# A change to a kernel

A Trainium2 kernel in raw Bass. Each change is traced through the code before it is run; then its result is given, and at the end why.

## The inputs

From the reference program:

~~~python
kernel_name = 'mk_macaron_d1_jaxref_r8_615368'
_drawn_inputs = setup_inputs
def setup_inputs(seed: int=0):
    np.random.seed(seed)
    _w = jnp.asarray
    def _L0_attn_setup():
        import jax, jax.numpy as jnp
        import numpy as np
        EPS = 1e-05
        NUM_HEADS = 16
        FEATURE_DIM = 16
        CHUNK = 64
        def _phi(x):
            f = x.shape[-1]
            return (x[..., :, None] * x[..., None, :]).reshape(*x.shape[:-1], f * f)
        key = jax.random.key(seed)
        ks = jax.random.split(key, 5)
        b, l, d = (4, 256, 128)
        h, f = (NUM_HEADS, FEATURE_DIM)
        hd = d // h
        scale = 0.02
        return {'hidden_states': jax.random.normal(ks[0], (b, l, d), jnp.float32), 'Wq': jax.random.normal(ks[1], (d, h * f), jnp.float32) * scale, 'Wk': jax.random.normal(ks[2], (d, h * f), jnp.float32) * scale, 'Wv': jax.random.normal(ks[3], (d, h * hd), jnp.float32) * scale, 'Wo': jax.random.normal(ks[4], (h * hd, d), jnp.float32) * scale}
    _L0_attn_in = _L0_attn_setup()
    def _L0_ffn_setup():
        import jax, jax.numpy as jnp
        import numpy as np
        K = 2
        CAP_FACTOR = 1.25
        key = jax.random.key(seed)
        ks = jax.random.split(key, 6)
        B, T, C, H, E = (8, 256, 128, 512, 8)
        return {'x': jax.random.normal(ks[0], (B, T, C), dtype=jnp.float32), 'Wr': jax.random.normal(ks[1], (C, E), dtype=jnp.float32) * 0.02, 'W1': jax.random.normal(ks[2], (E, C, H), dtype=jnp.float32) * 0.02, 'b1': jax.random.normal(ks[3], (E, H), dtype=jnp.float32) * 0.02, 'W2': jax.random.normal(ks[4], (E, H, C), dtype=jnp.float32) * 0.02, 'b2': jax.random.normal(ks[5], (E, C), dtype=jnp.float32) * 0.02}
    _L0_ffn_in = _L0_ffn_setup()
    _d = {'L0_attn_hidden_states': _L0_attn_in['hidden_states'], 'L0_attn_Wq': _L0_attn_in['Wq'], 'L0_attn_Wk': _L0_attn_in['Wk'], 'L0_attn_Wv': _L0_attn_in['Wv'], 'L0_attn_Wo': _L0_attn_in['Wo'], 'L0_ffn_Wr': _L0_ffn_in['Wr'], 'L0_ffn_W1': _L0_ffn_in['W1'], 'L0_ffn_b1': _L0_ffn_in['b1'], 'L0_ffn_W2': _L0_ffn_in['W2'], 'L0_ffn_b2': _L0_ffn_in['b2']}
    _x0 = _d['L0_attn_hidden_states']
    _d['L0_attn_hidden_states'] = jax.random.normal(jax.random.fold_in(jax.random.key(seed), 1), (8, 256, 128), dtype=_x0.dtype)
    del _x0
    return _d
def setup_inputs(seed=0):
    import zlib
    import numpy as np
    out = dict(_drawn_inputs(seed))
    spreads = {}
    factors = {'L0_attn_Wq': 6.404,
     'L0_attn_Wk': 6.228,
     'L0_attn_Wv': 4.762,
     'L0_attn_Wo': 4.704,
     'L0_ffn_Wr': 4.659,
     'L0_ffn_W1': 5.232,
     'L0_ffn_b1': 8.0,
     'L0_ffn_W2': 4.298,
     'L0_ffn_b2': 8.0}
    for name, (base, spread) in spreads.items():
        noise = np.random.default_rng([zlib.crc32(name.encode()), seed]).standard_normal(out[name].shape)
        drawn = base * np.exp(spread * noise) if base else spread * noise
        out[name] = jnp.asarray(drawn.astype(out[name].dtype))
    for name, factor in factors.items():
        out[name] = (out[name] * factor).astype(out[name].dtype)
    return out
~~~

## The kernel

This version passes the check below. Parts that the changes do not touch are left out, as marked.

~~~python
import concourse.bass as bass
from concourse import mybir
from contextlib import ExitStack
P = 128
B, T, C = 8, 256, 128
E, HID, K_TOP = 8, 512, 2
CAP = int(T / E * 1.25)
HEADS, F, HD = 16, 16, C // 16
TT = T // P
NT = B * TT
GB = 4
NG = B // GB
GT = GB * TT
SLOTS = E * CAP
KT = 3
SP_ = KT * P
GS = GB * CAP
HC = HID // P
NP = B // 2
PT = 2 * T
PTT = 2 * TT
LN_RING = 4
VW = 32
W1_RING = 7
WARM_UP = 24
LN_EPS = 1e-5
DEN_EPS = 1e-5
BIG = 1e30
HEAD_ORDER = [0, 2, 4, 6, 1, 3, 5, 7, 8, 10, 12, 14, 9, 11, 13, 15]
HALF = HEADS // 2
ROWS = 4 * F
LOADS = 6
A_RING = 6
ON_SCALAR = {("dph", 0, 0), ("dph", 0, 1), ("dph", 1, 0), ("dph", 1, 1), ("dpl", 0, 0), ("dpl", 1, 0),
             ("ot", 1, 0), ("v", 1), ("v", 2), ("v", 3), ("v", 6), ("v", 7),
             ("xe", 0), ("xe", 1), ("xe", 3), ("xe", 4), ("xe", 5)}
SPLIT_BEHIND = {("nm", 0, 1): 1, ("c2", 0, 0): 2, ("ps", 0, 0): 1, ("up", 0, 0, 0): 1, ("up", 0, 0, 1): 1,
                ("up", 0, 0, 2): 1, ("up", 0, 0, 3): 1}
MISC = ("wc", "rx", "rl", "bt", "xt", "lg", "ps", "ot", "pw", "dph", "dpl", "yt", "cb", "qk", "v", "ox", "oT", "wo")
def weave(main, *sides):
    behind = [[] for _ in main]
    for start, every, stages in sides:
        for j, stage in enumerate(stages):
            behind[min(int(start + j * every), len(main) - 1)].append(stage)
    out = []
    for entry, extra in zip(main, behind):
        out += entry + extra
    return out
def stage_order():
    def norm(which, pair):
        return [("ln1", which, pair), ("lnx", which, pair), ("ln2", which, pair)]
    def choose(l, g):
        return [("lg", l, g, 1), ("c1", l, g), ("c2", l, g), ("ps", l, g)]
    def spread(l, g):
        return [("sm", l, g), ("pw", l, g)] + [("ot", l, g, i) for i in range(GB)]
    def dispatch(l, g):
        return [(kind, l, g, i) for i in range(GB) for kind in ("dph", "dpl")]
    def combine(l, g):
        cb = [("cb", l, g, i) for i in range(GB)]
        if (l, g) == (1, NG - 1):
            return [("yt", l, g, 1), ("yt", l, g, 2), ("yl", l, g, 1), ("yt", l, g, 3), ("ca", l, g),
                    ("yl", l, g, 2), ("yl", l, g, 3)] + cb
        return [("yt", l, g, 1), ("yt", l, g, 2), ("yl", l, g, 1), ("yl", l, g, 2)] + cb
    def weigh(l, g):
        return [("yt", l, g, 0), ("yl", l, g, 0)]
    def heads(p):
        return [("qk", p, w, c) for w in range(2) for c in range(2)]
    def experts(l, g):
        main = [[("up", l, g, 0)]]
        for e in range(E):
            if e + 1 < E:
                main.append([("up", l, g, e + 1)])
            main.append([("down", l, g, e)])
        return main
    order = [("wc",), ("rx", 0), ("ln1", 0, 0), ("rx", 1), ("ln1", 0, 1), ("warm", 6, 0), ("rl", 0), ("nm", 0, 0),
             ("rl", 1), ("nm", 0, 1), ("warm", 30, 1), ("bt",)]
    c, d = choose(0, 0), dispatch(0, 0)
    order += c[1:3] + [("warm", 10, 2), c[3], ("warm", 8, 3)] + weave([[x] for x in d], (4, 1, norm(0, 2)))
    order += weave(experts(0, 0), (.5, .5, norm(0, 3)), (0, 1, [("xt", 0, 2), ("lg", 0, 1, 0)]), (3.5, 1, [("xt", 0, 3)]),
                   (4.5, 1, choose(0, 1)), (4.5, 2, [("ex", 0, 0), ("ex", 0, 1), ("sq", 0)]),
                   (11, 1, spread(0, 0)[:1]), (8, 1, dispatch(0, 1)), (12, 1, spread(0, 0)[1:4]),
                   (22, 0, [("yt", 0, 0, 0), ("ot", 0, 0, 2), ("yl", 0, 0, 0), ("ot", 0, 0, 3)]))
# ... lines 83 to 112 left out
    order += weave(experts(1, 1), (0, 1.5, combine(1, 0)), (3.5, 1, spread(1, 1)), (13, 1.5, weigh(1, 1)))
    order += combine(1, 1)
    return order
def macaron_program(nc, x_in, wq_in, wk_in, wv_in, wo_in, wr_in, w1_in, b1_in, w2_in, b2_in, out):
    f32, f16, i32 = mybir.dt.float32, mybir.dt.float16, mybir.dt.int32
    ALU, ACT, AX = mybir.AluOpType, mybir.ActivationFunctionType, mybir.AxisListType
    ORDER = stage_order()
    nth, seen, count_of = {}, {}, {}
    item = {}
    for s in ORDER:
        nth[s] = seen.get(s[0], 0)
        count_of[s] = dict(seen)
        seen[s[0]] = nth[s] + 1
        if s[0] in MISC:
            item[s] = len(item)
    def before(stage, kind):
        return count_of[stage].get(kind, 0)
    ctx = ExitStack()
    with ctx:
        def sb(name, shape, dt=f32):
            return ctx.enter_context(nc.sbuf_tensor(name, shape, dt))
        def sem(name):
            return ctx.enter_context(nc.semaphore(name))
# ... lines 136 to 149 left out
        lg = sb("lg", [P, GT, E])
# ... lines 151 to 165 left out
        xe = sb("xe", [P, 2, 2, E, GS], f16)
        hid = sb("hid", [P, 2, HC, GS])
# ... lines 168 to 171 left out
        w1 = sb("w1", [P, 2, E, HID], f16)
        w2 = sb("w2", [P, E, HC, C])
        biasT = sb("biasT", [P, E * HC + E])
        wsm = sb("wsm", [P, 2, 8 + 3 * 256 - 128], f16)
        wo = sb("wo", [P, C])
        qk16 = sb("qk16", [P, 2, 2, 2, 2, T], f16)
        stack = sb("stack", [P, 2, 2, HALF, T], f16)
        amat = sb("amat", [P, A_RING, 2, T + P])
        wsml = amat[:, 0, :, :].rearrange("p h c -> p (h c)")[:, 0:648]
        w1s = amat[:, 1:6, :, :].rearrange("p s h c -> p (s h c)")[:, 0:W1_RING * HID].rearrange("p (s c) -> p s c", c=HID)
        vst = sb("vst", [P, 4, TT, HEADS // 2, 2 * VW])
        xy = sb("xy", [P, 2, 2, T])
# ... lines 184 to 186 left out
        oT = sb("oT", [P, T])
        eps = sb("eps", [P, 1])
        warm = sb("warm", [P, 1])
# ... lines 190 to 195 left out
        iota_i = cand[:, :, :].rearrange("p t e -> p (t e)")[:, 0:CAP].bitcast(i32)
        rank_i = rest[:, 0, :].bitcast(i32)
        psS = ctx.enter_context(nc.psum_tensor("psS", [P, 4, 512], f32))
        psY = ctx.enter_context(nc.psum_tensor("psY", [P, 2, 512], f32))
        psM = ctx.enter_context(nc.psum_tensor("psM", [P, 2, 512], f32))
        scr = nc.dram_tensor("qk_parts", [NP, 2, 2, 2, 2, P, T], f16, kind="Internal").ap()
        x_loaded = [sem(f"x_loaded{c}") for c in range(4)]
        wr_loaded, wqkv_loaded = sem("wr_loaded"), sem("wqkv_loaded")
        bias_loaded = sem("bias_loaded")
        w1_loaded = [sem(f"w1_loaded{c}") for c in range(E)]
# ... lines 206 to 208 left out
        zeros_made = sem("zeros_made")
        wsm_hi, wsm_split = sem("wsm_hi"), sem("wsm_split")
        w1_hi, w1_split = sem("w1_hi"), sem("w1_split")
        bank_ready = [sem(f"bank_ready{c}") for c in range(2)]
        bank_taken = [sem(f"bank_taken{c}") for c in range(2)]
        var_ready, std_ready, x_split = sem("var_ready"), sem("std_ready"), sem("x_split")
        mean_made = sem("mean_made")
        nm_ready, first_hi, first_split = sem("nm_ready"), sem("first_hi"), sem("first_split")
# ... lines 217 to 219 left out
        h_ready, h_taken = sem("h_ready"), sem("h_taken")
        y_ready, y_taken = sem("y_ready"), sem("y_taken")
        yh_ready, yl_ready = sem("yh_ready"), sem("yl_ready")
        qk_hi = sem("qk_hi")
        qk_stored = [sem(f"qk_stored{c}") for c in range(4)]
        stack_loaded = [sem(f"stack_loaded{c}") for c in range(2)]
        s_ready, s_taken, a_ready = sem("s_ready"), sem("s_taken"), sem("a_ready")
        av_done, xy_taken = sem("av_done"), sem("xy_taken")
        dve_step, pool_step, act_step = sem("dve_step"), sem("pool_step"), sem("act_step")
        stored = sem("stored")
        units = [(l, g) for l in range(2) for g in range(NG)]
        def wait_ready(eng, stage):
            k = item[stage]
            eng.wait_ge(bank_ready[k % 2], k // 2 + 1)
        def wait_taken(eng, stage):
            k = item[stage]
            eng.wait_ge(bank_taken[k % 2], k // 2 + 1)
        def by_scalar(stage):
            return (stage[:2] if stage[0] in ("v", "xe") else stage[:3]) in ON_SCALAR
        def move(eng, dst, src):
            if eng is nc.scalar:
                return eng.activation(dst, src, ACT.Copy)
            return eng.tensor_copy(dst, src)
        def move_out(eng, s):
# ... lines 244 to 268 left out
            elif kind == "xe":
                _, b, half = s
                if b >= 2:
                    wait_ready(eng, ("ox", b - 2))
                eng.wait_ge(av_done, 4 * b + 2 * half + 2)
                move(eng, xy[:, b % 2, half, :], psY[:, half, 0:T]).then_inc(xy_taken, 1)
        def last_unit(stage):
            return stage[0] == "cb" and stage[1:3] == units[-1]
        def weighted(stage):
            _, l, g, k = stage
            if (l, g) == units[-1] and k >= KT - 1:
                half = k - (KT - 1)
                return KT - 1, slice(half * GB // 2, (half + 1) * GB // 2)
            return k, slice(0, GB)
        def weighted_in(stage):
            k, rows = weighted(stage)
            w = (rows.stop - rows.start) * P
            return (yp[:, nth[stage] % 2, 0:w].rearrange("p (b c) -> p b c", c=C),
                    y16[:, 0, rows, k * P:(k + 1) * P], y16[:, 1, rows, k * P:(k + 1) * P])
        def bank(stage):
            return psS[:, stage[3], :] if last_unit(stage) else psM[:, item[stage] % 2, :]
        def bank16(stage):
            return bank(stage).bitcast(f16)
        def taken(stage):
            return bank_taken[item[stage] % 2]
        def token_parts(which, p):
            if which == 1:
                return xa[:, :, :, :], xTa[:, :, :, :]
            q = slice(PTT * (p % 2), PTT * (p % 2 + 1))
            return xf[:, p // 2, :, q, :], xTf[:, :, q, :]
        def parity(l, g):
            return (l * NG + g) % 2
        WR, WQ, WV = slice(0, 8), (8, 264), 520
        def by_half(row, w, j):
            return row[:, WQ[w] + j * P:WQ[w] + (j + 1) * P].rearrange("p (f a c) -> p f a c", f=F, c=2)
        def from_heads(w, j):
            return wsml[:, WQ[w]:WQ[w] + 256].rearrange("p (a j c f) -> p j f a c", j=2, c=2, f=F)[:, j]
        def in_half(pair):
            return 4 * (pair // 4) + 2 * (pair % 2) + (pair % 4) // 2
        block = ctx.enter_context(nc.Block())
        @block.sync
        def _(sp):
            def load_x(c):
                sp.dma_start(x[:, 4 * c:4 * c + 4, :],
                             x_in[2 * c:2 * c + 2].rearrange("b (t p) c -> p (b t) c", p=P)).then_inc(x_loaded[c], 16)
            load_x(0)
            load_x(1)
            sp.dma_start(bias_rows[0:E * HC], b1_in.rearrange("e (h c) -> (e h) c", c=P)).then_inc(bias_loaded, 16)
            sp.dma_start(bias_rows[E * HC:], b2_in).then_inc(bias_loaded, 16)
            for e in range(E):
                if e >= W1_RING:
                    sp.wait_ge(w1_split, e - W1_RING + 1)
                sp.dma_start(w1s[:, e % W1_RING, :], w1_in[e]).then_inc(w1_loaded[e], 16)
                sp.dma_start(w2[:, e, :, :], w2_in[e].rearrange("(h p) c -> p h c", p=P)).then_inc(w2_loaded[e], 16)
                if e in (1, 2):
                    load_x(e + 1)
                elif e == 4:
                    sp.dma_start(wsml[:, 8:264], wq_in).then_inc(wqkv_loaded, 16)
                    sp.dma_start(wsml[:, 264:520], wk_in).then_inc(wqkv_loaded, 16)
                    sp.dma_start(wsml[:, 520:648], wv_in).then_inc(wqkv_loaded, 16)
                    sp.dma_start(wo[:, :], wo_in).then_inc(wo_loaded, 16)
            n_stored = 0
            for s in ORDER:
                if s[0] == "qk":
                    _, p, w, c = s
                    wait_taken(sp, s)
                    sp.dma_start(scr[p, w, c].rearrange("b a r t -> r (b a) t"),
                                 qk16[:, w, c, :, :, :]).then_inc(qk_stored[2 * w + c], 16)
                elif s[0] == "ld":
                    b = s[1]
                    p = b // 2
                    for c in range(4):
                        sp.wait_ge(qk_stored[c], 16 * (p + 1))
                    if b >= 2:
                        sp.wait_ge(s_ready, (b - 1) * HEADS // 2)
                    for j in range(2):
                        row = ROWS * j
                        q, k = scr[p, 0, j, b % 2], scr[p, 1, j, b % 2]
                        q = q.rearrange("a (f h) t -> (a f) (h t)", f=F).unsqueeze(1).broadcast_to([2 * F, 2, HALF * T])
                        k = k.rearrange("a (f h) t -> f a (h t)", f=F)
                        sp.dma_start(stack[row:row + ROWS, b % 2, 0, :, :], q).then_inc(stack_loaded[b % 2], 16)
                        for part in range(2):
                            r = row + 2 * F * part
                            sp.dma_start(stack[r:r + 2 * F, b % 2, 1, :, :], k).then_inc(stack_loaded[b % 2], 16)
                elif s[0] == "cb" and s[1] == 1:
                    _, _, g, i = s
                    wait_taken(sp, s)
                    b = g * GB + i
                    sp.dma_start(out[b].rearrange("(t p) c -> p t c", p=P),
                                 x[:, TT * b:TT * b + TT, :]).then_inc(stored, 16)
                    n_stored += 1
            sp.wait_ge(stored, 16 * n_stored)
        @block.gpsimd
        def _(pool):
            steps = [0]
            def link(ins):
                steps[0] += 1
                ins.then_inc(pool_step, 1)
                pool.wait_ge(pool_step, steps[0])
            pool.memset(eps[:, :], LN_EPS).then_inc(eps_made, 1)
            pool.memset(ident16[:, :], 0.0)
            pool.memset(ones16[:, :], 1.0).then_inc(ones_made, 1)
            pool.iota(iota_i, pattern=[[1, CAP]], base=1, channel_multiplier=0)
            pool.iota(rank_i, pattern=[[-1, E]], base=E, channel_multiplier=0)
            link(pool.memset(ident[:, :], 0.0))
            pool.memset(mean[:, :], 1.0 / P).then_inc(mean_made, 1)
            pool.affine_select(out=ident16[:, :], in_=ident16[:, :], pattern=[[-1, P]], compare_op=ALU.not_equal,
                               fill=1.0, base=0, channel_multiplier=1)
            pool.affine_select(out=ident[:, :], in_=ident[:, :], pattern=[[-1, P]], compare_op=ALU.not_equal,
                               fill=1.0, base=0, channel_multiplier=1)
            pool.affine_select(out=upper16[:, :], in_=ones16[:, :], pattern=[[1, P]], compare_op=ALU.is_gt,
                               fill=0.0, base=0, channel_multiplier=-1)
            pool.tensor_copy(iota[:, :], iota_i)
            pool.tensor_copy(rank[:, :], rank_i).then_inc(consts_made, 1)
            pool.memset(oh[:, :, :, SLOTS:], 0.0)
            pm = pmask[:, :].rearrange("p (b k a e) -> p b k a e", b=GB, k=KT, a=2)
            link(pool.memset(pmask[:, :], 1.0))
            link(pool.affine_select(out=pm, in_=pm, pattern=[[0, GB], [P, KT], [0, 2], [-CAP, E]],
                                    compare_op=ALU.is_ge, fill=0.0, base=0, channel_multiplier=1))
            last = pool.affine_select(out=pm, in_=pm, pattern=[[0, GB], [-P, KT], [0, 2], [CAP, E]],
                                      compare_op=ALU.is_gt, fill=0.0, base=CAP, channel_multiplier=-1)
            last.then_inc(consts_made, 1)
            pool.memset(yT[:, :, :, SLOTS:], 0.0).then_inc(zeros_made, 1)
            link(pool.memset(vst[:, :, :, :, :], 0.0))
            pool.memset(vst[:, :, :, :, 2 * HD:2 * HD + 1], 1.0)
            pool.memset(vst[:, :, :, :, VW + 2 * HD + 1:VW + 2 * HD + 2], 1.0).then_inc(zeros_made, 1)
            for p in range(2):
                pool.wait_ge(first_hi, p + 1)
                parts = token_parts(0, p)[0]
                pool.tensor_tensor(parts[:, 1], xn[:, p], parts[:, 0], ALU.subtract).then_inc(first_split, 1)
            pool.wait_ge(wsm_hi, 1)
            pool.tensor_tensor(wsm[:, 1, WR], wsml[:, WR], wsm[:, 0, WR], ALU.subtract).then_inc(wsm_split, 1)
            for e in range(E):
                if e == 2:
                    pool.wait_ge(oh_ready, GB)
                pool.wait_ge(w1_hi, e + 1)
                pool.tensor_tensor(w1[:, 1, e, :], w1s[:, e % W1_RING, :], w1[:, 0, e, :], ALU.subtract).then_inc(w1_split, 1)
            pool.wait_ge(wsm_hi, 2)
            for w in range(2):
                for j in range(2):
                    pool.tensor_tensor(by_half(wsm[:, 1, :], w, j), from_heads(w, j), by_half(wsm[:, 0, :], w, j), ALU.subtract)
            pool.tensor_tensor(wsm[:, 1, WV:], wsml[:, WV:], wsm[:, 0, WV:], ALU.subtract).then_inc(wsm_split, 1)
            for s in ORDER:
                if s[0] == "sc":
                    n = nth[s]
                    pool.wait_ge(s_taken, n + 1)
                    d = amat[:, n % A_RING, :, 0:2 * P].rearrange("p h (c t) -> p h c t", t=P)
                    pool.affine_select(out=d, in_=d, pattern=[[0, 2], [0, 2], [1, P]], compare_op=ALU.is_ge,
                                       fill=0.0, base=0, channel_multiplier=-1).then_inc(a_ready, 1)
        @block.scalar
        def _(act):
            act.dma_start(wsml[:, WR], wr_in).then_inc(wr_loaded, 16)
            act.wait_ge(eps_made, 1)
            act.activation(warm[:, :], eps[:, :], ACT.Sqrt)
            def split_w1(e):
                act.wait_ge(w1_loaded[e], 16)
                act.activation(w1[:, 0, e, :], w1s[:, e % W1_RING, :], ACT.Copy).then_inc(w1_hi, 1)
            n_w1 = 0
            for s in ORDER:
                kind = s[0]
                n = nth[s]
                if kind == "ln1":
# ... lines 431 to 459 left out
                elif kind == "up":
# ... lines 461 to 465 left out
                    for c in range(HC):
                        if c % 2 == 0:
                            act.wait_ge(h_ready, 2 * n + c // 2 + 1)
                        ins = act.activation(hid[:, n % 2, c, :], psS[:, 2 * (n % 2) + c // 2, (c % 2) * GS:(c % 2 + 1) * GS],
                                             ACT.Relu, bias=biasT[:, e * HC + c:e * HC + c + 1])
                    ins.then_inc(h_taken, 1)
                elif kind == "down":
                    _, l, g, e = s
                    if n == 0:
                        act.wait_ge(zeros_made, 1)
                    act.wait_ge(y_ready, n + 1)
                    act.activation(yT[:, parity(l, g), :, e * CAP:(e + 1) * CAP],
                                   psY[:, n % 2, 0:GS].rearrange("p (b c) -> p b c", b=GB), ACT.Identity,
                                   bias=biasT[:, E * HC + e:E * HC + e + 1]).then_inc(y_taken, 1)
                elif kind == "yt":
                    _, l, g, k = s
# ... lines 482 to 493 left out
                elif kind == "sc":
                    act.wait_ge(s_ready, n + 1)
                    if n >= A_RING:
                        act.wait_ge(av_done, (n - A_RING) // 2 + 1)
                    act.activation(amat[:, n % A_RING, :, :], psS[:, 2 * (n % 2):2 * (n % 2) + 2, 0:T + P], ACT.Square)\
                        .then_inc(s_taken, 1)
                elif kind == "oT":
                    wait_ready(act, s)
                    act.activation(oT[:, :], bank(s)[:, 0:T], ACT.Copy).then_inc(taken(s), 1)
                if s == ("bt",):
                    act.wait_ge(wr_loaded, 16)
                    act.activation(wsm[:, 0, WR], wsml[:, WR], ACT.Copy).then_inc(wsm_hi, 1)
                for _ in range(SPLIT_BEHIND.get(s, 0)):
                    split_w1(n_w1)
                    n_w1 += 1
                if s == ("up", 0, 0, 1):
                    act.wait_ge(wqkv_loaded, 48)
                    for w in range(2):
                        for j in range(2):
                            act.activation(by_half(wsm[:, 0, :], w, j), from_heads(w, j), ACT.Copy)
                    act.activation(wsm[:, 0, WV:], wsml[:, WV:], ACT.Copy).then_inc(wsm_hi, 1)
            assert n_w1 == E
        @block.vector
        def _(dve):
            steps = [0]
            def link(ins):
                steps[0] += 1
                ins.then_inc(dve_step, 1)
                dve.wait_ge(dve_step, steps[0])
            def over_experts(t):
                return t[:, :].unsqueeze(2).broadcast_to([P, GT, E])
            ranks = rank[:, :].unsqueeze(1).broadcast_to([P, GT, E])
            dve.wait_ge(consts_made, 1)
            for s in ORDER:
                kind = s[0]
                n = nth[s]
                if kind == "wc":
# ... lines 531 to 643 left out
                elif kind == "pw":
                    _, l, g = s
                    if n == 0:
                        dve.wait_ge(consts_made, 2)
                    wait_ready(dve, s)
                    pm = yp[:, 0, 0:GB * KT * 2 * E]
                    if before(s, "yt"):
                        dve.wait_ge(yl_ready, before(s, "yt"))
                    dve.tensor_tensor(pm, bank(s)[:, 0:GB * KT * 2 * E], pmask[:, :], ALU.mult).then_inc(taken(s), 1)
                    wait_taken(dve, s)
                    link(dve.tensor_reduce(pslot[:, parity(l, g), :], pm.rearrange("p (s a) -> p s a", a=2 * E), AX.X, ALU.add))
# ... lines 655 to 696 left out
        def _(pe):
            mm = pe.matmul
            def take_bank(stage):
                k = item[stage]
                if k >= 2:
                    pe.wait_ge(bank_taken[k % 2], k // 2)
            def three(dst, lhs, rhs):
                mm(dst, lhs(0), rhs(0), start=True, stop=False)
                mm(dst, lhs(0), rhs(1), start=False, stop=False)
                return mm(dst, lhs(1), rhs(0), start=False, stop=True)
# ... lines 707 to 715 left out
            def keep_warm(count):
                for _ in range(count):
                    mm(psS[:, 0, 0:P], ones16[:, :], ones16[:, :], start=True, stop=True)
            keep_warm(WARM_UP)
            pe.wait_ge(consts_made, 1)
            for s in ORDER:
                kind = s[0]
                n = nth[s]
                if kind in MISC:
                    if not last_unit(s):
                        take_bank(s)
                    m = bank(s)
                last = None
                if kind == "warm":
# ... lines 730 to 799 left out
                elif kind == "up":
# ... lines 801 to 805 left out
                            wait_taken(pe, ("dpl", l, g, i))
                    if n < E:
                        pe.wait_ge(w1_split, e + 1)
                    if n >= 2:
                        pe.wait_ge(h_taken, n - 1)
                    if before(s, "sc"):
                        pe.wait_ge(s_taken, before(s, "sc"))
                    for c in range(HC):
                        dst = psS[:, 2 * (n % 2) + c // 2, (c % 2) * GS:(c % 2 + 1) * GS]
                        ins = three(dst, lambda a: w1[:, a, e, c * P:(c + 1) * P], lambda a: xe[:, u, a, e, :])
                        if c % 2:
                            ins.then_inc(h_ready, 1)
                elif kind == "down":
                    _, l, g, e = s
                    pe.wait_ge(h_taken, n + 1)
                    if n < E:
                        pe.wait_ge(w2_loaded[e], 16)
                    if n >= 2:
                        pe.wait_ge(y_taken, n - 1)
                    if before(s, "xe"):
                        pe.wait_ge(xy_taken, before(s, "xe"))
                    for c in range(HC):
                        ins = mm(psY[:, n % 2, 0:GS], w2[:, e, c, :], hid[:, n % 2, c, :], start=(c == 0), stop=(c == HC - 1))
                    ins.then_inc(y_ready, 1)
                elif kind == "yt":
                    _, l, g, k = s
# ... lines 832 to 836 left out
                        last = pe.transpose(m[:, j * P:(j + 1) * P], yT[:, parity(l, g), i, k * P:(k + 1) * P], ident[:, :])
                elif kind == "ca":
                    pe.wait_ge(yl_ready, nth[("yl",) + s[1:3] + (1,)] + 1)
                    pe.wait_ge(h_taken, before(s, "up"))
                    u = parity(*s[1:3])
                    for i in range(GB):
                        wait_taken(pe, ("ot",) + s[1:3] + (i,))
# ... lines 844 to 866 left out
                elif kind == "sc":
                    _, b, pair = s
                    if pair == 0:
                        pe.wait_ge(stack_loaded[b % 2], LOADS * 16 * (b // 2 + 1))
                    if n >= 2:
                        pe.wait_ge(s_taken, n - 1)
                    else:
                        pe.wait_ge(h_taken, before(s, "up"))
                    h = in_half(pair)
                    for st in range(TT):
                        for j in range(2):
                            rows = slice(ROWS * j, ROWS * (j + 1))
                            d = psS[:, 2 * (n % 2) + j, :]
                            q, k = stack[rows, b % 2, 0, h, :], stack[rows, b % 2, 1, h, :]
                            if st == 0:
                                mm(d[:, P:P + T], k[:, 0:P], q, start=True, stop=True)
# ... lines 883 to 885 left out
                elif kind == "av":
                    _, b, q = s
                    half = q // 2
                    if q == 0:
                        wait_taken(pe, ("v", b))
                    pe.wait_ge(a_ready, 2 * n + 2)
                    if q % 2 == 0:
                        if b:
                            pe.wait_ge(xy_taken, 2 * (b - 1) + half + 1)
                        else:
                            pe.wait_ge(y_taken, before(s, "down"))
                    for st in range(TT):
                        for j in range(4):
                            h = HEAD_ORDER[4 * q + j]
                            col = VW * ((h % 8) // 2)
                            a = amat[:, (2 * n + j // 2) % A_RING, j % 2, :]
                            v = vst[:, b % 4, st, h // 2, VW * (h % 2):VW * (h % 2) + VW]
                            if st == 0:
                                mm(psY[col:col + VW, half, 0:T], v, a[:, P:P + T], start=(q % 2 == 0), stop=False)
                            else:
                                ins = mm(psY[col:col + VW, half, P:T], v, a[:, 0:P], start=False, stop=(q % 2 == 1))
                    ins.then_inc(av_done, 1)
                elif kind == "ox":
                    b = s[1]
                    pe.wait_ge(xy_taken, 2 * b + 2)
                    for t in range(TT):
                        for half in range(2):
                            o = (2 * t + half) * P
# ... lines 914 to 922 left out
                    for t in range(TT):
                        last = mm(m[:, t * P:(t + 1) * P], oT[:, t * P:(t + 1) * P], wo[:, :], start=True, stop=True)
                if kind in MISC:
                    last.then_inc(bank_ready[item[s] % 2], 1)
INPUTS = ["L0_attn_hidden_states", "L0_attn_Wq", "L0_attn_Wk", "L0_attn_Wv", "L0_attn_Wo",
          "L0_ffn_Wr", "L0_ffn_W1", "L0_ffn_b1", "L0_ffn_W2", "L0_ffn_b2"]
def kernel(**inputs):
    import numpy as np
    import concourse.bacc as bacc
    from concourse.bass_utils import run_bass_kernel_spmd
    nc = bacc.Bacc("TRN2", target_bir_lowering=False, num_devices=1)
    arrays, args = {}, []
    for name in INPUTS:
        a = np.ascontiguousarray(inputs[name])
        arrays[f"in_{name}"] = a
        args.append(nc.dram_tensor(f"in_{name}", a.shape, mybir.dt.from_np(a.dtype), kind="ExternalInput").ap())
    args.append(nc.dram_tensor("out", (B, T, C), mybir.dt.float32, kind="ExternalOutput").ap())
    macaron_program(nc, *args)
    return run_bass_kernel_spmd(nc, [arrays], core_ids=[0]).results[0]["out"]
~~~

## The check

Each version is built for the chip and then run in the instruction-level simulator with its race detector on. The run must end, and the outputs must be finite and agree with the reference within bounds. A version can fail by a data race, a semaphore race, a deadlock, NaN or inf, wrong values, a read of memory that it has not written, or a refusal by the build. The simulator fills memory that was never written with NaN and refuses most reads of bytes that still belong to an earlier tile.

## Change 1, to the kernel above

~~~diff
--- before.py
+++ after.py
@@ -31,11 +31,10 @@
 ROWS = 4 * F
 LOADS = 6
 A_RING = 6
+BANKS = 4
 ON_SCALAR = {("dph", 0, 0), ("dph", 0, 1), ("dph", 1, 0), ("dph", 1, 1), ("dpl", 0, 0), ("dpl", 1, 0),
              ("ot", 1, 0), ("v", 1), ("v", 2), ("v", 3), ("v", 6), ("v", 7),
              ("xe", 0), ("xe", 1), ("xe", 3), ("xe", 4), ("xe", 5)}
-SPLIT_BEHIND = {("nm", 0, 1): 1, ("c2", 0, 0): 2, ("ps", 0, 0): 1, ("up", 0, 0, 0): 1, ("up", 0, 0, 1): 1,
-                ("up", 0, 0, 2): 1, ("up", 0, 0, 3): 1}
 MISC = ("wc", "rx", "rl", "bt", "xt", "lg", "ps", "ot", "pw", "dph", "dpl", "yt", "cb", "qk", "v", "ox", "oT", "wo")
 def weave(main, *sides):
     behind = [[] for _ in main]
@@ -73,10 +72,10 @@
             main.append([("down", l, g, e)])
         return main
     order = [("wc",), ("rx", 0), ("ln1", 0, 0), ("rx", 1), ("ln1", 0, 1), ("warm", 6, 0), ("rl", 0), ("nm", 0, 0),
-             ("rl", 1), ("nm", 0, 1), ("warm", 30, 1), ("bt",)]
+             ("rl", 1), ("nm", 0, 1), ("w1", 0), ("warm", 30, 1), ("bt",), ("wr",)]
     c, d = choose(0, 0), dispatch(0, 0)
-    order += c[1:3] + [("warm", 10, 2), c[3], ("warm", 8, 3)] + weave([[x] for x in d], (4, 1, norm(0, 2)))
-    order += weave(experts(0, 0), (.5, .5, norm(0, 3)), (0, 1, [("xt", 0, 2), ("lg", 0, 1, 0)]), (3.5, 1, [("xt", 0, 3)]),
+    order += c[1:3] + [("w1", 1), ("w1", 2), ("warm", 10, 2), c[3], ("w1", 3), ("warm", 8, 3)] + weave([[x] for x in d], (4, 1, norm(0, 2)))
+    order += weave(experts(0, 0), (0, 0, [("w1", 4)]), (1, 2, [("w1", 5), ("w1", 6), ("w1", 7)]), (1, 0, [("wqkv",)]), (.5, .5, norm(0, 3)), (0, 1, [("xt", 0, 2), ("lg", 0, 1, 0)]), (3.5, 1, [("xt", 0, 3)]),
                    (4.5, 1, choose(0, 1)), (4.5, 2, [("ex", 0, 0), ("ex", 0, 1), ("sq", 0)]),
                    (11, 1, spread(0, 0)[:1]), (8, 1, dispatch(0, 1)), (12, 1, spread(0, 0)[1:4]),
                    (22, 0, [("yt", 0, 0, 0), ("ot", 0, 0, 2), ("yl", 0, 0, 0), ("ot", 0, 0, 3)]))
@@ -113,20 +112,55 @@
     order += weave(experts(1, 1), (0, 1.5, combine(1, 0)), (3.5, 1, spread(1, 1)), (13, 1.5, weigh(1, 1)))
     order += combine(1, 1)
     return order
+ON_ACT = ("wr", "w1", "wqkv", "ln1", "nm", "ex", "sq", "rx", "bt", "up", "down", "yt", "qk", "sc", "oT")
+ON_DVE = ("wc", "rl", "nm", "ln1", "lnx", "ln2", "xt", "lg", "c1", "c2", "sm", "ps", "pw", "yt", "yl", "cb", "qk", "ox", "wo")
+MOVED = ("ot", "dph", "dpl", "v", "xe")
+NOT_ON_PE = ("wr", "w1", "wqkv", "ln1", "nm", "lnx", "ln2", "c1", "c2", "sm", "ex", "sq", "yl", "xe", "ld")
+def by_scalar(stage):
+    return (stage[:2] if stage[0] in ("v", "xe") else stage[:3]) in ON_SCALAR
+def stage_orders():
+    order = stage_order()
+    on_pe = [s for s in order if s[0] not in NOT_ON_PE]
+    on_act = [s for s in order if s[0] in ON_ACT or s[0] in MOVED and by_scalar(s)]
+    on_dve = [s for s in order if s[0] in ON_DVE or s[0] in MOVED and not by_scalar(s)]
+    on_sp = [s for s in order if s[0] in ("qk", "ld") or s[0] == "cb" and s[1] == 1]
+    return on_pe, on_act, on_dve, on_sp
+def share_banks(on_pe):
+    free = list(range(BANKS))
+    last, count = {}, {}
+    bank_of, prior, use = {}, {}, {}
+    for s in on_pe:
+        if s[0] == "av" and s[2] % 2:
+            bank_of[s] = bank_of[("av", s[1], s[2] - 1)]
+            free.append(bank_of[s])
+        elif s[0] in MISC + ("down", "av"):
+            if s[0] == "cb" and s[1:3] == (1, NG - 1):
+                b = BANKS + s[3]
+            else:
+                b = free.pop(0)
+                prior[s] = last.get(b)
+                last[b] = s
+                if s[0] != "av":
+                    free.append(b)
+            bank_of[s] = b
+            if s[0] in MISC:
+                use[s] = count.get(b, 0)
+                count[b] = use[s] + 1
+    return bank_of, prior, use
 def macaron_program(nc, x_in, wq_in, wk_in, wv_in, wo_in, wr_in, w1_in, b1_in, w2_in, b2_in, out):
     f32, f16, i32 = mybir.dt.float32, mybir.dt.float16, mybir.dt.int32
     ALU, ACT, AX = mybir.AluOpType, mybir.ActivationFunctionType, mybir.AxisListType
-    ORDER = stage_order()
-    nth, seen, count_of = {}, {}, {}
-    item = {}
-    for s in ORDER:
-        nth[s] = seen.get(s[0], 0)
-        count_of[s] = dict(seen)
-        seen[s[0]] = nth[s] + 1
-        if s[0] in MISC:
-            item[s] = len(item)
-    def before(stage, kind):
-        return count_of[stage].get(kind, 0)
+    PE_ORDER, ACT_ORDER, DVE_ORDER, SP_ORDER = stage_orders()
+    nth = {}
+    for on_engine in (PE_ORDER, ACT_ORDER, DVE_ORDER, SP_ORDER):
+        seen = {}
+        for s in on_engine:
+            place = nth.setdefault(s, seen.get(s[0], 0))
+            seen[s[0]] = place + 1
+    bank_of, prior, use = share_banks(PE_ORDER)
+    wide = [s for s in PE_ORDER if s[0] in ("up", "sc")]
+    def before(on_engine, stage, kind):
+        return sum(s[0] == kind for s in on_engine[:on_engine.index(stage)])
     ctx = ExitStack()
     with ctx:
         def sb(name, shape, dt=f32):
@@ -196,8 +230,7 @@
         iota_i = cand[:, :, :].rearrange("p t e -> p (t e)")[:, 0:CAP].bitcast(i32)
         rank_i = rest[:, 0, :].bitcast(i32)
         psS = ctx.enter_context(nc.psum_tensor("psS", [P, 4, 512], f32))
-        psY = ctx.enter_context(nc.psum_tensor("psY", [P, 2, 512], f32))
-        psM = ctx.enter_context(nc.psum_tensor("psM", [P, 2, 512], f32))
+        psB = ctx.enter_context(nc.psum_tensor("psB", [P, BANKS, 512], f32))
         scr = nc.dram_tensor("qk_parts", [NP, 2, 2, 2, 2, P, T], f16, kind="Internal").ap()
         x_loaded = [sem(f"x_loaded{c}") for c in range(4)]
         wr_loaded, wqkv_loaded = sem("wr_loaded"), sem("wqkv_loaded")
@@ -209,8 +242,8 @@
         zeros_made = sem("zeros_made")
         wsm_hi, wsm_split = sem("wsm_hi"), sem("wsm_split")
         w1_hi, w1_split = sem("w1_hi"), sem("w1_split")
-        bank_ready = [sem(f"bank_ready{c}") for c in range(2)]
-        bank_taken = [sem(f"bank_taken{c}") for c in range(2)]
+        bank_ready = [sem(f"bank_ready{c}") for c in range(BANKS + GB)]
+        bank_taken = [sem(f"bank_taken{c}") for c in range(BANKS + GB)]
         var_ready, std_ready, x_split = sem("var_ready"), sem("std_ready"), sem("x_split")
         mean_made = sem("mean_made")
         nm_ready, first_hi, first_split = sem("nm_ready"), sem("first_hi"), sem("first_split")
@@ -224,18 +257,21 @@
         qk_stored = [sem(f"qk_stored{c}") for c in range(4)]
         stack_loaded = [sem(f"stack_loaded{c}") for c in range(2)]
         s_ready, s_taken, a_ready = sem("s_ready"), sem("s_taken"), sem("a_ready")
-        av_done, xy_taken = sem("av_done"), sem("xy_taken")
+        av_done = sem("av_done")
+        xy_taken = [sem(f"xy_taken{c}") for c in range(2)]
         dve_step, pool_step, act_step = sem("dve_step"), sem("pool_step"), sem("act_step")
         stored = sem("stored")
         units = [(l, g) for l in range(2) for g in range(NG)]
         def wait_ready(eng, stage):
-            k = item[stage]
-            eng.wait_ge(bank_ready[k % 2], k // 2 + 1)
+            eng.wait_ge(bank_ready[bank_of[stage]], use[stage] + 1)
         def wait_taken(eng, stage):
-            k = item[stage]
-            eng.wait_ge(bank_taken[k % 2], k // 2 + 1)
-        def by_scalar(stage):
-            return (stage[:2] if stage[0] in ("v", "xe") else stage[:3]) in ON_SCALAR
+            eng.wait_ge(bank_taken[bank_of[stage]], use[stage] + 1)
+        def wide_slot(stage):
+            return 2 * (wide.index(stage) % 2)
+        def half_taken(stage):
+            return xy_taken[int(by_scalar(stage))]
+        def half_bank(b, half):
+            return bank_of[("av", b, 2 * half)]
         def move(eng, dst, src):
             if eng is nc.scalar:
                 return eng.activation(dst, src, ACT.Copy)
@@ -271,7 +307,7 @@
                 if b >= 2:
                     wait_ready(eng, ("ox", b - 2))
                 eng.wait_ge(av_done, 4 * b + 2 * half + 2)
-                move(eng, xy[:, b % 2, half, :], psY[:, half, 0:T]).then_inc(xy_taken, 1)
+                move(eng, xy[:, b % 2, half, :], psB[:, half_bank(b, half), 0:T]).then_inc(half_taken(s), 1)
         def last_unit(stage):
             return stage[0] == "cb" and stage[1:3] == units[-1]
         def weighted(stage):
@@ -286,11 +322,11 @@
             return (yp[:, nth[stage] % 2, 0:w].rearrange("p (b c) -> p b c", c=C),
                     y16[:, 0, rows, k * P:(k + 1) * P], y16[:, 1, rows, k * P:(k + 1) * P])
         def bank(stage):
-            return psS[:, stage[3], :] if last_unit(stage) else psM[:, item[stage] % 2, :]
+            return psS[:, stage[3], :] if last_unit(stage) else psB[:, bank_of[stage], :]
         def bank16(stage):
             return bank(stage).bitcast(f16)
         def taken(stage):
-            return bank_taken[item[stage] % 2]
+            return bank_taken[bank_of[stage]]
         def token_parts(which, p):
             if which == 1:
                 return xa[:, :, :, :], xTa[:, :, :, :]
@@ -328,7 +364,7 @@
                     sp.dma_start(wsml[:, 520:648], wv_in).then_inc(wqkv_loaded, 16)
                     sp.dma_start(wo[:, :], wo_in).then_inc(wo_loaded, 16)
             n_stored = 0
-            for s in ORDER:
+            for s in SP_ORDER:
                 if s[0] == "qk":
                     _, p, w, c = s
                     wait_taken(sp, s)
@@ -408,7 +444,7 @@
                 for j in range(2):
                     pool.tensor_tensor(by_half(wsm[:, 1, :], w, j), from_heads(w, j), by_half(wsm[:, 0, :], w, j), ALU.subtract)
             pool.tensor_tensor(wsm[:, 1, WV:], wsml[:, WV:], wsm[:, 0, WV:], ALU.subtract).then_inc(wsm_split, 1)
-            for s in ORDER:
+            for s in PE_ORDER:
                 if s[0] == "sc":
                     n = nth[s]
                     pool.wait_ge(s_taken, n + 1)
@@ -420,11 +456,7 @@
             act.dma_start(wsml[:, WR], wr_in).then_inc(wr_loaded, 16)
             act.wait_ge(eps_made, 1)
             act.activation(warm[:, :], eps[:, :], ACT.Sqrt)
-            def split_w1(e):
-                act.wait_ge(w1_loaded[e], 16)
-                act.activation(w1[:, 0, e, :], w1s[:, e % W1_RING, :], ACT.Copy).then_inc(w1_hi, 1)
-            n_w1 = 0
-            for s in ORDER:
+            for s in ACT_ORDER:
                 kind = s[0]
                 n = nth[s]
                 if kind == "ln1":
@@ -466,7 +498,7 @@
                     for c in range(HC):
                         if c % 2 == 0:
                             act.wait_ge(h_ready, 2 * n + c // 2 + 1)
-                        ins = act.activation(hid[:, n % 2, c, :], psS[:, 2 * (n % 2) + c // 2, (c % 2) * GS:(c % 2 + 1) * GS],
+                        ins = act.activation(hid[:, n % 2, c, :], psS[:, wide_slot(s) + c // 2, (c % 2) * GS:(c % 2 + 1) * GS],
                                              ACT.Relu, bias=biasT[:, e * HC + c:e * HC + c + 1])
                     ins.then_inc(h_taken, 1)
                 elif kind == "down":
@@ -475,7 +507,7 @@
                         act.wait_ge(zeros_made, 1)
                     act.wait_ge(y_ready, n + 1)
                     act.activation(yT[:, parity(l, g), :, e * CAP:(e + 1) * CAP],
-                                   psY[:, n % 2, 0:GS].rearrange("p (b c) -> p b c", b=GB), ACT.Identity,
+                                   bank(s)[:, 0:GS].rearrange("p (b c) -> p b c", b=GB), ACT.Identity,
                                    bias=biasT[:, E * HC + e:E * HC + e + 1]).then_inc(y_taken, 1)
                 elif kind == "yt":
                     _, l, g, k = s
@@ -495,24 +527,24 @@
                     act.wait_ge(s_ready, n + 1)
                     if n >= A_RING:
                         act.wait_ge(av_done, (n - A_RING) // 2 + 1)
-                    act.activation(amat[:, n % A_RING, :, :], psS[:, 2 * (n % 2):2 * (n % 2) + 2, 0:T + P], ACT.Square)\
+                    act.activation(amat[:, n % A_RING, :, :], psS[:, wide_slot(s):wide_slot(s) + 2, 0:T + P], ACT.Square)\
                         .then_inc(s_taken, 1)
                 elif kind == "oT":
                     wait_ready(act, s)
                     act.activation(oT[:, :], bank(s)[:, 0:T], ACT.Copy).then_inc(taken(s), 1)
-                if s == ("bt",):
+                elif kind == "wr":
                     act.wait_ge(wr_loaded, 16)
                     act.activation(wsm[:, 0, WR], wsml[:, WR], ACT.Copy).then_inc(wsm_hi, 1)
-                for _ in range(SPLIT_BEHIND.get(s, 0)):
-                    split_w1(n_w1)
-                    n_w1 += 1
-                if s == ("up", 0, 0, 1):
+                elif kind == "w1":
+                    e = s[1]
+                    act.wait_ge(w1_loaded[e], 16)
+                    act.activation(w1[:, 0, e, :], w1s[:, e % W1_RING, :], ACT.Copy).then_inc(w1_hi, 1)
+                elif kind == "wqkv":
                     act.wait_ge(wqkv_loaded, 48)
                     for w in range(2):
                         for j in range(2):
                             act.activation(by_half(wsm[:, 0, :], w, j), from_heads(w, j), ACT.Copy)
                     act.activation(wsm[:, 0, WV:], wsml[:, WV:], ACT.Copy).then_inc(wsm_hi, 1)
-            assert n_w1 == E
         @block.vector
         def _(dve):
             steps = [0]
@@ -524,7 +556,7 @@
                 return t[:, :].unsqueeze(2).broadcast_to([P, GT, E])
             ranks = rank[:, :].unsqueeze(1).broadcast_to([P, GT, E])
             dve.wait_ge(consts_made, 1)
-            for s in ORDER:
+            for s in DVE_ORDER:
                 kind = s[0]
                 n = nth[s]
                 if kind == "wc":
@@ -647,8 +679,8 @@
                         dve.wait_ge(consts_made, 2)
                     wait_ready(dve, s)
                     pm = yp[:, 0, 0:GB * KT * 2 * E]
-                    if before(s, "yt"):
-                        dve.wait_ge(yl_ready, before(s, "yt"))
+                    if before(DVE_ORDER, s, "yt"):
+                        dve.wait_ge(yl_ready, before(DVE_ORDER, s, "yt"))
                     dve.tensor_tensor(pm, bank(s)[:, 0:GB * KT * 2 * E], pmask[:, :], ALU.mult).then_inc(taken(s), 1)
                     wait_taken(dve, s)
                     link(dve.tensor_reduce(pslot[:, parity(l, g), :], pm.rearrange("p (s a) -> p s a", a=2 * E), AX.X, ALU.add))
@@ -697,9 +729,25 @@
         def _(pe):
             mm = pe.matmul
             def take_bank(stage):
-                k = item[stage]
-                if k >= 2:
-                    pe.wait_ge(bank_taken[k % 2], k // 2)
+                user = prior[stage]
+                if user is None:
+                    return
+                if user[0] == "down":
+                    pe.wait_ge(y_taken, nth[user] + 1)
+                elif user[0] == "av":
+                    xe_of = ("xe", user[1], user[2] // 2)
+                    pe.wait_ge(half_taken(xe_of), nth[xe_of] + 1)
+                else:
+                    wait_taken(pe, user)
+            def take_wide(stage):
+                i = wide.index(stage)
+                if i < 2:
+                    return
+                user = wide[i - 2]
+                if user[0] == "up":
+                    pe.wait_ge(h_taken, nth[user] + 1)
+                else:
+                    pe.wait_ge(s_taken, nth[user] + 1)
             def three(dst, lhs, rhs):
                 mm(dst, lhs(0), rhs(0), start=True, stop=False)
                 mm(dst, lhs(0), rhs(1), start=False, stop=False)
@@ -718,12 +766,12 @@
                     mm(psS[:, 0, 0:P], ones16[:, :], ones16[:, :], start=True, stop=True)
             keep_warm(WARM_UP)
             pe.wait_ge(consts_made, 1)
-            for s in ORDER:
+            for s in PE_ORDER:
                 kind = s[0]
                 n = nth[s]
+                if s in prior and not last_unit(s):
+                    take_bank(s)
                 if kind in MISC:
-                    if not last_unit(s):
-                        take_bank(s)
                     m = bank(s)
                 last = None
                 if kind == "warm":
@@ -806,12 +854,9 @@
                             wait_taken(pe, ("dpl", l, g, i))
                     if n < E:
                         pe.wait_ge(w1_split, e + 1)
-                    if n >= 2:
-                        pe.wait_ge(h_taken, n - 1)
-                    if before(s, "sc"):
-                        pe.wait_ge(s_taken, before(s, "sc"))
+                    take_wide(s)
                     for c in range(HC):
-                        dst = psS[:, 2 * (n % 2) + c // 2, (c % 2) * GS:(c % 2 + 1) * GS]
+                        dst = psS[:, wide_slot(s) + c // 2, (c % 2) * GS:(c % 2 + 1) * GS]
                         ins = three(dst, lambda a: w1[:, a, e, c * P:(c + 1) * P], lambda a: xe[:, u, a, e, :])
                         if c % 2:
                             ins.then_inc(h_ready, 1)
@@ -820,12 +865,8 @@
                     pe.wait_ge(h_taken, n + 1)
                     if n < E:
                         pe.wait_ge(w2_loaded[e], 16)
-                    if n >= 2:
-                        pe.wait_ge(y_taken, n - 1)
-                    if before(s, "xe"):
-                        pe.wait_ge(xy_taken, before(s, "xe"))
                     for c in range(HC):
-                        ins = mm(psY[:, n % 2, 0:GS], w2[:, e, c, :], hid[:, n % 2, c, :], start=(c == 0), stop=(c == HC - 1))
+                        ins = mm(bank(s)[:, 0:GS], w2[:, e, c, :], hid[:, n % 2, c, :], start=(c == 0), stop=(c == HC - 1))
                     ins.then_inc(y_ready, 1)
                 elif kind == "yt":
                     _, l, g, k = s
@@ -837,7 +878,8 @@
                         last = pe.transpose(m[:, j * P:(j + 1) * P], yT[:, parity(l, g), i, k * P:(k + 1) * P], ident[:, :])
                 elif kind == "ca":
                     pe.wait_ge(yl_ready, nth[("yl",) + s[1:3] + (1,)] + 1)
-                    pe.wait_ge(h_taken, before(s, "up"))
+                    pe.wait_ge(h_taken, before(PE_ORDER, s, "up"))
+                    pe.wait_ge(s_taken, before(PE_ORDER, s, "sc"))
                     u = parity(*s[1:3])
                     for i in range(GB):
                         wait_taken(pe, ("ot",) + s[1:3] + (i,))
@@ -868,15 +910,12 @@
                     _, b, pair = s
                     if pair == 0:
                         pe.wait_ge(stack_loaded[b % 2], LOADS * 16 * (b // 2 + 1))
-                    if n >= 2:
-                        pe.wait_ge(s_taken, n - 1)
-                    else:
-                        pe.wait_ge(h_taken, before(s, "up"))
+                    take_wide(s)
                     h = in_half(pair)
                     for st in range(TT):
                         for j in range(2):
                             rows = slice(ROWS * j, ROWS * (j + 1))
-                            d = psS[:, 2 * (n % 2) + j, :]
+                            d = psS[:, wide_slot(s) + j, :]
                             q, k = stack[rows, b % 2, 0, h, :], stack[rows, b % 2, 1, h, :]
                             if st == 0:
                                 mm(d[:, P:P + T], k[:, 0:P], q, start=True, stop=True)
@@ -889,11 +928,6 @@
                     if q == 0:
                         wait_taken(pe, ("v", b))
                     pe.wait_ge(a_ready, 2 * n + 2)
-                    if q % 2 == 0:
-                        if b:
-                            pe.wait_ge(xy_taken, 2 * (b - 1) + half + 1)
-                        else:
-                            pe.wait_ge(y_taken, before(s, "down"))
                     for st in range(TT):
                         for j in range(4):
                             h = HEAD_ORDER[4 * q + j]
@@ -901,13 +935,14 @@
                             a = amat[:, (2 * n + j // 2) % A_RING, j % 2, :]
                             v = vst[:, b % 4, st, h // 2, VW * (h % 2):VW * (h % 2) + VW]
                             if st == 0:
-                                mm(psY[col:col + VW, half, 0:T], v, a[:, P:P + T], start=(q % 2 == 0), stop=False)
+                                mm(psB[col:col + VW, half_bank(b, half), 0:T], v, a[:, P:P + T], start=(q % 2 == 0), stop=False)
                             else:
-                                ins = mm(psY[col:col + VW, half, P:T], v, a[:, 0:P], start=False, stop=(q % 2 == 1))
+                                ins = mm(psB[col:col + VW, half_bank(b, half), P:T], v, a[:, 0:P], start=False, stop=(q % 2 == 1))
                     ins.then_inc(av_done, 1)
                 elif kind == "ox":
                     b = s[1]
-                    pe.wait_ge(xy_taken, 2 * b + 2)
+                    for half in range(2):
+                        pe.wait_ge(half_taken(("xe", b, half)), nth[("xe", b, half)] + 1)
                     for t in range(TT):
                         for half in range(2):
                             o = (2 * t + half) * P
@@ -923,7 +958,7 @@
                     for t in range(TT):
                         last = mm(m[:, t * P:(t + 1) * P], oT[:, t * P:(t + 1) * P], wo[:, :], start=True, stop=True)
                 if kind in MISC:
-                    last.then_inc(bank_ready[item[s] % 2], 1)
+                    last.then_inc(bank_ready[bank_of[s]], 1)
 INPUTS = ["L0_attn_hidden_states", "L0_attn_Wq", "L0_attn_Wk", "L0_attn_Wv", "L0_attn_Wo",
           "L0_ffn_Wr", "L0_ffn_W1", "L0_ffn_b1", "L0_ffn_W2", "L0_ffn_b2"]
 def kernel(**inputs):
~~~

### Trace

1. The hunks, in order.
- `BANKS = 4` is added and `SPLIT_BEHIND` goes. `("w1", e)`, `("wr",)` and `("wqkv",)` become stages of the order.
- `stage_orders` filters one order into four engine orders. `share_banks` deals banks 0..3 to MISC, `down` and `av`.
- `nth` is filled over four lists; `item` goes; `before` takes an order.
- `psY` and `psM` (2+2 banks) become `psB` (4 banks).
- `bank_ready` and `bank_taken` grow from 2 to 8 each; `xy_taken` becomes two, one per engine.
- `up` and `sc` use `wide_slot`, and PE waits through `take_wide`.
- `down` and `av` write `psB`, and PE waits through `take_bank`. `ca` gains an `s_taken` wait, and `ox` waits per half.
- The Scalar splits become `elif` branches.

2. Capacity. `psS` 4 + `psB` 4 = 8 banks of 2 KiB, the whole of PSUM, as before. The semaphores grow by 6+6+1 = 13; the printed lists are far from 256.

3. Are the moved splits at the same places? Before: `nm(0,1)`:1, `c2`:2, `ps`:1, up 0..3: one each, total 8. Now `("w1",0)` follows `nm 0 1`; `c[1:3]` ends with c2, then w1 1 and 2; w1 3 follows `c[3]`. `experts` gives main[0]=up0, [1]=up1, [2]=down0, [3]=up2, [4]=down1, [5]=up3. The side (0,0) puts w1 4 behind up0, and (1,2) puts 5, 6, 7 behind indices 1, 3, 5. `wqkv` at index 1 comes after w1 5, as the old code ran it. These sides are listed first, so nothing else slips between. `wr` sits right behind `bt`. All eight occur once, ascending, so Pool's `w1_hi, e + 1` counts and `wsm_hi` 1, 2 hold.

4. Does a filter lose a stage? PE drops only kinds that run elsewhere; `warm` and `ca` stay. `ON_ACT` has the branches printed: up, down, yt, sc, oT, wr, w1, wqkv. MOVED stages split by `by_scalar`, a disjoint test. SP gets qk, ld and cb with l == 1. Branches in left-out lines cannot be checked.

5. `nth`. PE fills first; for shared kinds `setdefault` returns PE's place and `seen` follows it. For `xe`, absent from PE, Scalar numbers its own b = 0, 1, 3, 4, 5 as 0..9, and Vector numbers b = 2, 6, 7 as 0..5. Would a global number be needed? `half_taken(s)` selects the engine's own semaphore, and every wait uses `nth[xe]+1`: b=2 half 0 gives `xy_taken[0]` ≥ 1, b=3 half 1 gives `xy_taken[1]` ≥ 6. Each semaphore has one incrementing engine, so no other increment can stand in.

6. Bank dealing by hand. The first four users get 0, 1, 2, 3 with prior None. The fifth gets 0 with prior the first. `av(b,0)` pops a bank without returning it; users between go to the other three; `av(b,1)` has no `prior` entry, takes the same bank and frees it. The next user of it has prior `("av", b, 0)`, and `take_bank` waits on `("xe", b, 0)`. For q = 2, 3 the half is 1. `half_bank(b, half)` reads `bank_of[("av", b, 2*half)]`, the same bank for writer and reader. The free list never empties with one half held.

7. Does accumulation survive? av writes columns groups at 0, 32, 64, 96 with start at q even and st 0; q odd accumulates with no foreign matmul in that bank, since it is withheld. The start clears a bank per quadrant, as the Trainium skill's PSUM page says, so a foreign start would hurt; none can be dealt there.

8. Can two engines' increments of one `bank_taken[b]` race? MISC A use 0, then down D, then MISC C use 1, all on bank b. PE waits `bank_taken` ≥ 1 before D, `y_taken` ≥ nth+1 before C, and C's taker waits `bank_ready` ≥ 2. So increment 2 follows increment 1 through PE, whichever engine makes it. An av between acts alike. `bank_ready` is raised only by PE, and matmuls complete in program order.

9. Wide slots. `wide.index % 2` gives banks 0-1 or 2-3; user i waits user i-2, with `h_taken` or `s_taken` at nth+1. At a change of kind, say wide i-2 = the second last up and i = first sc, `h_taken` covers the reader of that slot; the old wait for all ups is not needed for the other slot. Reader and writer share `wide_slot(s)`. Later sc before up: `s_taken`, nth+1, likewise.

10. The last unit. cb has bank 4..7 for semaphores and `psS[:, s[3], :]` for data, use 0, no prior. `ca` waits all earlier ups and, newly, all earlier scs; so `psS` is drained. Closed by `pe.wait_ge(h_taken, before(PE_ORDER, s, "up"))`, since the last ups stand behind every sc on Scalar.

11. PE may now run further ahead of its takers. Does a printed operand depend on the old two-item bound? `ox` waits both halves; `av` waits `v` and `a_ready`; `down` waits `h_taken` n+1; `ca` waits the ot stages. `hid[n % 2]` is rewritten after `h_ready` of up n, which PE issues after down n-2. For `yp`, pw's reduce is linked, so a later Vector `yt` is ordered after it; PE's `yt` is too: near the end of unit (0,0) PE's users run d5, ot0, down6, d6, ot1, down7, d7, yt, and ot1 is four after d5, a Vector dpl taken behind the linked reduce. Waits in `move_out` and the combine tiles are partly left out.

12. Deadlock? A bank user waits takers that stand earlier in the one order for MISC and down, because they share a position. For an av bank the taker `xe` is its own stage, and the bank returns after up to three others. If xe stood later than that user, PE could stall while Scalar waits for a later sc. The xe positions lie in the left-out order lines; nothing printed places one too late.

13. The `amat` alias over `w1s` and `wsml`: Scalar's first sc write follows `s_ready`, PE having waited `w1_split` 8 in the ups; that PE order is unchanged.

14. Weighing. No printed line gives a fault. The riskiest new access is the first user of a bank after an av half; `pe.wait_ge(half_taken(xe_of), nth[xe_of] + 1)` closes its race. The residual risk is a stall from xe's unseen place, or a left-out wait that leaned on the two-bank bound. The forecast is that the check passes.

Verdict before the run: it passes the check (chance of passing: 77 in 100).

### Result

The version passed the check. It also gave the right result on a Trainium2 chip.

## Why change 1 passed

A near version failed with a data race:

~~~text
PsumBankConflict: PSUM bank conflict (core 0): PE WRITE(psB) and the earlier DVE READ(psB) both use PSUM bank 5, partitions 0-31, and nothing orders them: the earlier instruction is DVE instruction #231 and engine PE is only synchronized with DVE instructions through #230.
Prior Instruction I-1565 : DVE TensorCopy wait:S[av_done]>=12 out=[dt.float32@xy_set+256:[[1024, 128], [1, 256]]] in=[dt.float32@psB_set+512:[[2048, 128], [1, 256]]]  update:S[xy_taken]++1
[cut]
~~~

From that version to this one:

~~~diff
--- before.py
+++ after.py
@@ -258,5 +258,6 @@
         stack_loaded = [sem(f"stack_loaded{c}") for c in range(2)]
         s_ready, s_taken, a_ready = sem("s_ready"), sem("s_taken"), sem("a_ready")
-        av_done, xy_taken = sem("av_done"), sem("xy_taken")
+        av_done = sem("av_done")
+        xy_taken = [sem(f"xy_taken{c}") for c in range(2)]
         dve_step, pool_step, act_step = sem("dve_step"), sem("pool_step"), sem("act_step")
         stored = sem("stored")
@@ -268,4 +269,6 @@
         def wide_slot(stage):
             return 2 * (wide.index(stage) % 2)
+        def half_taken(stage):
+            return xy_taken[int(by_scalar(stage))]
         def half_bank(b, half):
             return bank_of[("av", b, 2 * half)]
@@ -305,5 +308,5 @@
                     wait_ready(eng, ("ox", b - 2))
                 eng.wait_ge(av_done, 4 * b + 2 * half + 2)
-                move(eng, xy[:, b % 2, half, :], psB[:, half_bank(b, half), 0:T]).then_inc(xy_taken, 1)
+                move(eng, xy[:, b % 2, half, :], psB[:, half_bank(b, half), 0:T]).then_inc(half_taken(s), 1)
         def last_unit(stage):
             return stage[0] == "cb" and stage[1:3] == units[-1]
@@ -733,5 +736,6 @@
                     pe.wait_ge(y_taken, nth[user] + 1)
                 elif user[0] == "av":
-                    pe.wait_ge(xy_taken, nth[("xe", user[1], user[2] // 2)] + 1)
+                    xe_of = ("xe", user[1], user[2] // 2)
+                    pe.wait_ge(half_taken(xe_of), nth[xe_of] + 1)
                 else:
                     wait_taken(pe, user)
@@ -938,5 +942,6 @@
                 elif kind == "ox":
                     b = s[1]
-                    pe.wait_ge(xy_taken, 2 * b + 2)
+                    for half in range(2):
+                        pe.wait_ge(half_taken(("xe", b, half)), nth[("xe", b, half)] + 1)
                     for t in range(TT):
                         for half in range(2):
~~~

The easiest place to break is the first matmul into a `psB` bank that an `av` half has used, because `xe` is copied out by Scalar for b = 0, 1, 3, 4, 5 and by Vector for b = 2, 6, 7. `nth` numbers `xe` per engine, since PE's order omits it. `take_bank` therefore needs a semaphore that only that engine raises: `pe.wait_ge(half_taken(xe_of), nth[xe_of] + 1)`.

The near version had one `xy_taken` for both engines but waited for the same per-engine number. Its message names a Vector copy with `S[av_done]>=12`, which is 4·2 + 2·1 + 2. So this is `("xe", 2, 1)`, reading `psB_set+512`, bank 1 of `psB` and bank 5 of PSUM.

Its `nth` is 1, so PE waited for 2. Scalar's four copies for b = 0 and 1 can already supply that. PE was thus synchronized with Vector only through #230, and wrote the bank. The message as shown, which is cut, does not print the PE instruction; it is likely the first of the bank's next user.

In this version `xy_taken[0]` is raised by Vector alone, so 2 means exactly `("xe", 2, 1)`. The deciding rule comes from the code: a count orders an event only if the number and the increments cover the same set. That unordered accesses by two engines to one bank and quadrant conflict is in the message and on the Trainium skill's PSUM page.

The trace in hindsight. The forecast was right. Step 5 decided it: it asked whether a global number was needed, and closed that with one incrementing engine per semaphore. Recounted, Scalar's places 0..9, Vector's 0..5, `xy_taken[0]` ≥ 1 for b=2 half 0 and `xy_taken[1]` ≥ 6 for b=3 half 1 all hold. Step 6 correctly led the bank's next user to that wait.

No conclusion is false here, but step 13 gives too little for `wsml`: Pool reads its query, key and value columns after the last `w1_split`, so `w1_split` 8 does not cover those reads, and the wait that covers them is not in the printed lines. The 13 added semaphores, the `w1` places and the user run in step 11 recount correctly.

Steps 4, 11, 12 and 13 rested partly on left-out lines. The result settles step 12's doubt about a stall from the place of `xe`, and step 11's doubt about a left-out wait leaning on the two-bank bound, as far as this program goes.

To carry over. When a kernel's stage numbers become per-engine while a stage kind is split over two engines, check that each semaphore waited on with such a number is raised only by that engine. Run the count for the first stage on the second engine, where earlier increments by the first can meet it.
